# A change to a kernel

A Trainium2 kernel in raw Bass. Each change is traced through the code before it is run; then its result is given, and at the end why.

## The inputs

From the reference program:

~~~python
kernel_name = 'mk_decoder_postln_d2_seqx_r8_df1e29'
~~~

The reference program's inputs, by name, type and shape:

~~~text
x: float32 [1, 1024, 128]
ctx_1024: float32 [1, 6404, 128]
mask_BxS2_ik0: int32 [1, 6404]
L0_attn_W_qkv: float32 [384, 128]
L0_attn_W_out: float32 [128, 128]
L0_xattn_Wq: float32 [128, 128]
L0_xattn_bq: float32 [128]
L0_xattn_Wk: float32 [128, 128]
L0_xattn_bk: float32 [128]
L0_xattn_Wv: float32 [128, 128]
L0_xattn_bv: float32 [128]
L0_xattn_Wo: float32 [128, 128]
L0_xattn_bo: float32 [128]
L0_ffn_Wqkv: float32 [6, 128, 3072]
L0_ffn_q_scale: float32 [6, 64]
L0_ffn_k_scale: float32 [6, 64]
L0_ffn_Wo: float32 [6, 1024, 128]
L0_ffn_ln_g: float32 [6, 128]
L0_ffn_ln_b: float32 [6, 128]
L0_ffn_W1: float32 [6, 128, 682]
L0_ffn_b1: float32 [6, 682]
L0_ffn_W2: float32 [6, 341, 128]
L0_ffn_b2: float32 [6, 128]
L1_attn_qkv_w: float32 [384, 128]
L1_attn_q_norm_w: float32 [8]
L1_attn_q_norm_b: float32 [8]
L1_attn_k_norm_w: float32 [8]
L1_attn_k_norm_b: float32 [8]
L1_attn_proj_w: float32 [128, 128]
L1_attn_proj_b: float32 [128]
L1_xattn_Wq: float32 [128, 1024]
L1_xattn_Wk: float32 [128, 1024]
L1_xattn_Wv: float32 [128, 1024]
L1_xattn_Wo: float32 [1024, 128]
L1_xattn_bo: float32 [128]
L1_ffn_w_gate: float32 [384, 128]
L1_ffn_w_up: float32 [384, 128]
L1_ffn_w_down: float32 [128, 384]
~~~

## The kernel

This version passes the check below. Parts that the changes do not touch are left out, as marked.

~~~python
from contextlib import ExitStack
import numpy as np
import concourse.bass as bass
from concourse import mybir
F32 = mybir.dt.float32
F32R = mybir.dt.float32r
BF16 = mybir.dt.bfloat16
ALU = mybir.AluOpType
ACT = mybir.ActivationFunctionType
AX = mybir.AxisListType
P = 128
T = 1024
D = 128
NTOK = T // P
BANK = 512
EPS = 1e-5
MASKED = -1e30
KEYS = 6404
SMALL_HEADS = 16
SMALL_DIM = D // SMALL_HEADS
GROUP = 64
WIN = 32
LDIM = 64
LHEADS = 16
LINNER = LHEADS * LDIM
LPAIRS = LHEADS // 2
SPAN = P + WIN
HID = int(D * 4 * 2 / 3)
HCH = [(0, 128), (128, 128), (256, HID - 256)]
QDIM = 384
QBLOCK = 32
ROUND = 1.5 * 2.0 ** 23
def at(i, per, c):
    return c if i is None else i * per + c
class Scope:
    def __init__(self, nc, ctx, tag):
        self.nc, self.ctx, self.tag = nc, ctx, tag
        self.sems = []
        ctx.callback(self.clear_semaphores)
    def clear_semaphores(self):
        if self.sems:
            self.nc.clear_and_free_semaphores(self.sems)
            self.nc.all_engine_barrier()
    def sb(self, name, shape, dt=F32):
        return self.ctx.enter_context(self.nc.sbuf_tensor(f"{self.tag}_{name}", shape, dt))
    def ps(self, name, shape, dt=F32):
        return self.ctx.enter_context(self.nc.psum_tensor(f"{self.tag}_{name}", shape, dt))
    def sem(self, name):
        self.sems.append(self.nc.alloc_semaphore(f"{self.tag}_{name}"))
        return self.sems[-1]
class Norm:
    def __init__(self, s, name, z, out, g, psum, ready, ready_per, work=None):
        self.z, self.out, self.ones, self.eps, self.ident, self.psum = z, out, g.mean_mat, g.eps, g.ident, psum
        self.inv = s.sb(f"{name}_inv", [P, NTOK])
        self.ready, self.ready_per = ready, ready_per
        self.dev, self.sq = work or (s.sb(f"{name}_dev", [P, T]), s.sb(f"{name}_sq", [P, T]))
        self.mean_done = s.sem(f"{name}_mean_done")
        self.dev_done = s.sem(f"{name}_dev_done")
        self.sq_done = s.sem(f"{name}_sq_done")
        self.var_done = s.sem(f"{name}_var_done")
        self.std_done = s.sem(f"{name}_std_done")
        self.inv_done = s.sem(f"{name}_inv_done")
        self.spread_done = s.sem(f"{name}_spread_done")
        self.gain_done = s.sem(f"{name}_gain_done")
        self.done = s.sem(f"{name}_done")
# ... lines 66 to 81 left out
    def vector(self, dve, i=None, gain=None, shift=None):
        dve.wait_ge(self.mean_done, at(i, 1, 1))
        dve.tensor_tensor(self.dev[:], self.z[:], self.psum[:], ALU.subtract).then_inc(self.dev_done, 1)
        dve.wait_ge(self.std_done, at(i, 1, 1))
        dve.reciprocal(self.inv[:], self.inv[:]).then_inc(self.inv_done, 1)
        dve.wait_ge(self.spread_done, at(i, 1, 1))
        if gain is None:
            dve.tensor_tensor(self.out[:], self.dev[:], self.psum[:], ALU.mult).then_inc(self.done, 1)
        else:
            dve.scalar_tensor_tensor(out=self.dev[:], in0=self.dev[:], scalar=gain, in1=self.psum[:],
                                     op0=ALU.mult, op1=ALU.mult).then_inc(self.gain_done, 1)
            dve.wait_ge(self.gain_done, at(i, 1, 1))
            dve.tensor_scalar(self.out[:], self.dev[:], shift, None, ALU.add).then_inc(self.done, 1)
    def scalar(self, act, i=None):
        act.wait_ge(self.dev_done, at(i, 1, 1))
        act.activation(self.sq[:], self.dev[:], ACT.Square).then_inc(self.sq_done, 1)
        act.wait_ge(self.var_done, at(i, 1, 1))
        act.activation(self.inv[:], self.psum[:, 0:NTOK], ACT.Sqrt, bias=self.eps[:, 0:1]).then_inc(self.std_done, 1)
# ... lines 100 to 105 left out
        def _(sp):
            sp.dma_start(g.xT[:], A["xT"]).then_inc(loaded, 16)
            sp.dma_start(g.ident[:], A["ident"]).then_inc(loaded, 16)
            sp.wait_ge(loaded, 32)
        @block.vector
        def _(dve):
            dve.memset(g.mean_mat[:], 1.0 / D)
            dve.memset(g.eps[:], EPS)
def linear_attention_stage(nc, A, g):
    BUCKET = 64
    NB = T // BUCKET
# ... lines 117 to 127 left out
        sums = s.sb("sums", [P, NB, D + 1])
# ... lines 129 to 158 left out
        heads = lambda ap: ap.rearrange("p (h e) -> p h e", e=SMALL_DIM)
        @block.sync
        def _(sp):
            sp.dma_start(w_qkv[:], A["W_qkvT"]).then_inc(loaded, 16)
            sp.dma_start(w_out[:], A["W_outT"]).then_inc(loaded, 16)
            sp.dma_start(same_head[:], A["same_head"]).then_inc(loaded, 16)
# ... lines 165 to 223 left out
            def linked(ins):
                n_link[0] += 1
                ins.then_inc(link, 1)
                dve.wait_ge(link, n_link[0])
# ... lines 228 to 264 left out
def masked_attention_stage(nc, A, g):
    NCH = A["mask_rows"].shape[0]
    with ExitStack() as outer:
# ... lines 268 to 270 left out
        with ExitStack() as ctx:
# ... lines 272 to 276 left out
            place = s.sb("place", [NCH, 1])
# ... lines 278 to 285 left out
            def _(sp):
                sp.dma_start(mask[:], A["mask_rows"]).then_inc(loaded, 16)
                sp.dma_start(consts[:], A["chunk_consts"]).then_inc(loaded, 16)
            @block.tensor
            def _(pe):
                pe.wait_ge(flag_done, 1)
                pe.matmul(small[0:NCH, 0:1], consts[:, 0:NCH], flag[:], start=True, stop=True).then_inc(place_ps, 1)
                pe.wait_ge(pick_done, 1)
                pe.matmul(small2[0:1, 0:NCH], consts[:, 2 * NCH:2 * NCH + 1], pick[:], start=True, stop=True)
                pe.matmul(small2[0:1, NCH:NCH + 1], consts[:, 2 * NCH + 1:2 * NCH + 2], flag[:],
                          start=True, stop=True, skip_group_check=True).then_inc(list_ps, 1)
            @block.vector
            def _(dve):
# ... lines 299 to 302 left out
                dve.wait_ge(place_ps, 1)
                dve.tensor_copy(place[:], small[0:NCH, 0:1]).then_inc(link, 1)
                dve.wait_ge(link, 2)
                dve.tensor_scalar(pick[:], consts[:, NCH:2 * NCH], place[:, 0:1], flag[:, 0:1],
# ... lines 307 to 311 left out
        def chunk(eng, a):
            c = eng.value_load(chunk_list[0:1, bass.ds(a, 1)], min_val=0, max_val=NCH - 1)
            return c, eng.snap(c * BANK)
        small_attention_stage(nc, A, g, "L0_xattn", g.xT, count=count, chunk=chunk)
def small_attention_stage(nc, A, g, name, q_src, k_src=None, v_src=None, count=None, chunk=None):
    G, R, W = 4, 4, P // 4
    E = SMALL_DIM
    NT = BANK // P
    NS, NX = 16 * G, 8 * G
    RING = 3
    SCALE = SMALL_DIM ** -0.5
# ... lines 323 to 327 left out
    steps = [[] for _ in range(NS)]
# ... lines 329 to 341 left out
    place = {u: n for n, u in enumerate(order)}
    NU, N0 = len(order), 2 * G
    assert NU % RING == 0
    with ExitStack() as ctx:
# ... lines 346 to 369 left out
        o_raw = s.sb("o_raw", [P, 2, BANK])
        o_new = s.sb("o_new", [P, 2, NT, R, E + 1])
        o = s.sb("o", [P, NTOK, G * R, E + 1])
        inv = s.sb("inv", [P, NTOK, G * R])
# ... lines 374 to 378 left out
        ring = s.ps("ring", [P, RING, BANK])
# ... lines 380 to 382 left out
        S = {n: s.sem(n) for n in names}
# ... lines 384 to 386 left out
        def run(eng, body):
            if count:
                with eng.Fori(0, count(eng)) as a:
                    body(lambda per, c: a * per + c, keys, keys)
            else:
                for k in range(T // BANK):
                    body(lambda per, c: k * per + c, k_src[:, cols(k)], v_src[:, cols(k)])
        N_LOADED = 16 * 8
        @block.sync
        def _(sp):
            for to, part in ((w_q, "wq"), (w_k, "wk"), (w_v, "wv"), (w_o, "wo"), (w_rows, "rows"), (bias_v, "bv"),
                             (bias_o, "bo")):
                sp.dma_start(to[:], A[f"{name}_{part}"]).then_inc(S["loaded"], 16)
            sp.dma_start(split[:], A["split_rows"]).then_inc(S["loaded"], 16)
            if count:
                with sp.Fori(0, count(sp)) as a:
                    c, start = chunk(sp, a)
                    sp.wait_ge(S["keys_free"], a + 1)
                    sp.dma_start(keys[:], A["ctxT"][:, bass.ds(start, BANK)]).then_inc(S["chunk_in"], 16)
                    sp.dma_start(m_int[W:W + 1, :], A["mask_rows"][bass.ds(c, 1), :]).then_inc(S["chunk_in"], 16)
        @block.tensor
        def _(pe):
            pe.wait_ge(S["loaded"], N_LOADED)
            pe.wait_ge(S["set_up"], 2)
            for n in range(G):
                for h in range(2):
                    l = 2 * n + h
                    if l >= RING:
                        pe.wait_ge(S["ring_free"], l - RING + 1)
                    pe.matmul(ring[:, l % RING, :], w_q[:, n, :], q_src[:, cols(h)], start=True, stop=False)
                    pe.matmul(ring[:, l % RING, :], w_rows[0:1, 0, n, :], extra[0:1, :], start=False, stop=True)\
                      .then_inc(S["ring_ps"], 1)
            def body(n_, kT, vT):
                def unit(kind, n, *arg):
                    l = place[(kind, n, *arg)]
                    to = ring[:, (N0 + l) % RING, :]
                    pe.wait_ge(S["ring_free"], n_(NU, N0 + l - RING + 1))
                    if kind == "K":
                        if n == 0:
# ... lines 426 to 435 left out
                    elif kind == "M":
                        t, r = arg
                        if (t, r) == (0, 0):
                            pe.wait_ge(S["ring_free"], n_(NU, N0 + place[("K", n)] + 1))
                        last = pe.matmul(to, q_m[rows(r), n, t * P:(t + 1) * P], k_s[rows(r), n, :],
                                         start=True, stop=True)
# ... lines 442 to 448 left out
                    elif kind == "O":
                        h = arg[0]
                        pe.wait_ge(S["acc_free"], n_(2 * G, 2 * n + h + 2))
                        for m in range(4):
                            last = pe.transpose(to[:, m * P:(m + 1) * P], o_raw[:, h, m * P:(m + 1) * P], g.ident[:])
                    last.then_inc(S["ring_ps"], 1)
                def weigh(x):
                    n, h, j = x // 8, x // 4 % 2, x % 4
                    if j == 0:
                        pe.wait_ge(S["acc_free"], n_(2 * G, 2 * n + h + 1))
                        if x == 0:
                            pe.wait_ge(S["ring_free"], n_(NU, N0 + place[("V", 1)] + 1))
                    pe.wait_ge(S["exp_done"], n_(NS, 2 * x + 2))
                    for r in range(R):
                        last = pe.matmul(acc[rows(r), :], v[:, j, R * n + r, :], p[:, 2 * (x % 2) + r // 2, r % 2, :],
                                         start=(j == 0), stop=(j == NT - 1), skip_group_check=True)
                    last.then_inc(S["pv_done"], 1)
                for u in opening:
                    unit(*u)
                for i, step in enumerate(steps):
                    n, h, j, pair = i // 16, i // 8 % 2, i // 2 % 4, i % 2
                    if i % 8 == 0:
                        pe.wait_ge(S["ring_free"], n_(NU, N0 + place[("T", n, h)] + 1))
                    if i >= 2:
                        pe.wait_ge(S["exp_done"], n_(NS, i - 1))
# ... lines 474 to 496 left out
        def _(act):
            for l in range(N0):
                act.wait_ge(S["ring_ps"], l + 1)
                if l >= 2:
                    act.wait_ge(S["ring_free"], l - 1)
                act.activation(hi[:, l % 2, :], ring[:, l % RING, :], ACT.Copy).then_inc(S["hi_done"], 1)
            act.sem_inc(S["acc_free"], 1)
            def body(n_, kT, vT):
                for n in range(G):
                    l = place[("K", n)]
                    act.wait_ge(S["ring_ps"], n_(NU, N0 + l + 1))
                    act.wait_ge(S["ring_free"], n_(NU, N0) if n < 2 else n_(NU, N0 + place[("K", n - 2)] + 1))
                    act.activation(hi[:, n % 2, :], ring[:, (N0 + l) % RING, :], ACT.Copy).then_inc(S["hi_done"], 1)
                def keep(n, h):
                    act.wait_ge(S["pv_done"], n_(NX, 8 * n + 4 * h + 4))
                    if n:
                        act.wait_ge(S["ring_ps"], n_(NU, N0 + place[("O", n - 1, h)] + 1))
                    act.activation(o_raw[:, h, :], acc[:], ACT.Copy).then_inc(S["acc_free"], 1)
                for i in range(NS):
                    n = i // 16
# ... lines 517 to 531 left out
            act.wait_ge(S["attT_ps"], 1)
            act.activation(attT[:], flat(0), ACT.Copy).then_inc(S["attT_done"], 1)
            norm.scalar(act)
        @block.gpsimd
# ... lines 536 to 543 left out
            def body(n_, kT, vT):
                for n in range(G):
                    for h in range(2):
                        k = 2 * n + h
                        mine = o[:, NT * h:NT * h + NT, R * n:R * n + R, :]
                        old = factor[:, n % 2, 0, NT * h:NT * h + NT, :].unsqueeze(3).to_broadcast([P, NT, R, E + 1])
                        pool.wait_ge(S["new_done"], n_(2 * G, k + 1))
                        pool.tensor_tensor(mine, mine, old, ALU.mult).then_inc(S["o_sum"], 1)
                        pool.wait_ge(S["o_sum"], n_(4 * G, 2 * k + 1))
                        pool.tensor_tensor(mine, mine, o_new[:, h, :, :, :], ALU.add).then_inc(S["o_sum"], 1)
            run(pool, body)
        @block.vector
        def _(dve):
# ... lines 557 to 563 left out
            for l in range(N0):
                n, h = l // 2, l % 2
                dve.wait_ge(S["hi_done"], l + 1)
                dve.scalar_tensor_tensor(out=q_m[:, n, cols(h)], in0=hi[:, l % 2, :], scalar=split[:, 0:1],
                                         in1=ring[:, l % RING, :], op0=ALU.mult, op1=ALU.add)\
                   .then_inc(S["ring_free"], 1)
            def body(n_, kT, vT):
                if count:
# ... lines 572 to 576 left out
                links = 0
                def linked(ins):
                    nonlocal links
                    links += 1
                    ins.then_inc(S["link"], 1)
                    dve.wait_ge(S["link"], n_(3 * G, 1 + links))
                for l, (kind, n, *arg) in enumerate(order):
# ... lines 584 to 588 left out
                    else:
                        dve.wait_ge(S["ring_ps"], n_(NU, N0 + l + 1))
                    if kind == "V":
                        ins = dve.tensor_tensor(
# ... lines 593 to 602 left out
                    elif kind == "O":
# ... lines 604 to 609 left out
                        ins = dve.tensor_tensor(o_new[:, h, :, :, :], src, new, ALU.mult)
                    ins.then_inc(S["ring_free"], 1)
                    if kind == "O":
                        dve.wait_ge(S["ring_free"], n_(NU, N0 + l + 1))
                        dve.sem_inc(S["new_done"], 1)
                    if (kind, n) == ("K", G - 1):
                        dve.wait_ge(S["ring_free"], n_(NU, N0 + l + 1))
                        dve.sem_inc(S["keys_free"], 1)
                    negative = top_at[:, n % 2, :, 3 * E:P:W]
                    if kind == "M" and tuple(arg) == (NTOK - 1, R - 1):
                        dve.wait_ge(S["ring_free"], n_(NU, N0 + l + 1))
                        dve.tensor_scalar(negative, top[:, n % 2, :, :], -1.0, None, ALU.mult)\
                           .then_inc(S["neg_done"], 1)
# ... lines 623 to 631 left out
            run(dve, body)
            dve.reciprocal(inv[:], o[:, :, :, E]).then_inc(S["inv_done"], 1)
            dve.wait_ge(S["inv_done"], 1)
            dve.tensor_tensor(att[:].rearrange("p t (h e) -> p t h e", e=E), o[:, :, :, 0:E],
                              inv[:].unsqueeze(3).to_broadcast([P, NTOK, G * R, E]), ALU.mult)\
               .then_inc(S["att_done"], 1)
            dve.wait_ge(S["y_ps"], 1)
            dve.scalar_tensor_tensor(out=y[:], in0=flat(2), scalar=bias_o[:, 0:1], in1=g.xT[:], op0=ALU.add,
                                     op1=ALU.add).then_inc(S["y_done"], 1)
            norm.vector(dve)
def cross_attention_stage(nc, A, g):
    N, HEADS = KEYS, LHEADS
    chunks = [(c, min(BANK, N - c)) for c in range(0, N, BANK)]
    tiles = [(c, min(P, N - c)) for c in range(0, N, P)]
    NCH, NT, PER = len(chunks), len(tiles), BANK // P
    OWN = NCH - 4
    TAIL = N - OWN * BANK
    def key_at(e, lo):
        return lo if lo < OWN * BANK else lo + e * TAIL
    order = [*range(OWN, NCH), *range(OWN)]
    couples = [order[n:n + 2] for n in range(0, NCH, 2)]
    NK = len(couples)
    groups = [range(PER * c, PER * c + PER) for c in range(NT // PER)]
    groups += [range(PER * len(groups), NT - 1), range(NT - 1, NT)]
    NV, V_EARLY = len(groups), len(groups) - 3
    N_SUM = NT - 2
    class Part:
        def __init__(self, sums, fills, ends, values):
            steps = [[[], [], []] for _ in range(NT if sums else NCH + 3)]
            pre, mid, post = range(3)
            if ends:
                last = 3 if sums else 0
                steps[last + 1][post] += [("U", 0, 0)]
                steps[last + 4][post] += [("Y", 0, 0)]
            if fills and sums:
                steps[0][pre] += [("Q", 0, 0)]
                for n, couple in enumerate(couples):
                    steps[2 + 2 * n if couple[0] >= OWN else PER * couple[-1] + 5][pre] += [("K", n, 0)]
                for n in range(NCH * NTOK // 2):
                    steps[4 + n * 45 // (NCH * NTOK // 2)][mid] += [("M", order[n // 4], n % 4)]
                steps[NT - 2][post] += [("T", 0, 0)]
            elif fills:
                steps[0][pre] += [("Q", 0, 0)]
                for n, c in enumerate(order):
                    if n % 2 == 0:
                        steps[n + 1][pre] += [("K", n // 2, 0)]
                    steps[n + 2][mid] += [("M", c, m) for m in range(NTOK // 2)]
                steps[NCH + 2][mid] += [("T", 0, 0)]
            for v in values:
                at_step = min(v + 3, NCH + 1) if not sums else PER * v + 6 if v < V_EARLY else (3, 6, 9)[v - V_EARLY]
                steps[at_step][pre] += [("V", v, 0)]
            self.sums, self.fills, self.ends, self.values = sums, fills, ends, values
            self.place, self.freed, self.copied = {}, [], []
            self.steps = []
            for step in steps:
                out = []
                for items in step:
                    out.append([(len(self.place) + n, *item) for n, item in enumerate(items)])
                    for item in items:
                        self.place[item] = len(self.freed)
                        self.freed.append(item[0] != "V")
                self.steps.append(out)
            self.kinds = [item[0] for item in self.place]
            self.n = len(self.kinds)
            self.n_freed = sum(self.freed)
            self.n_copied = self.n - self.n_freed
    early, late = range(V_EARLY), range(V_EARLY, NV)
    first = Part(False, True, False, range(NV))
    head_0 = Part(True, True, False, ())
    odd = Part(True, True, True, early)
    even = Part(True, True, True, late)
    head_15 = Part(True, False, True, ())
    ending = Part(False, False, True, ())
    LOOPS = (HEADS - 2) // 2
    loop_n, loop_freed = odd.n + even.n, odd.n_freed + even.n_freed
    assert loop_n % 2 == 0
    with ExitStack() as ctx:
# ... lines 709 to 721 left out
        part = s.sb("part", [P, NTOK, NCH])
# ... lines 723 to 725 left out
        inv = s.sb("inv", [P, BANK])
        o_raw = s.sb("o_raw", [P, BANK])
# ... lines 728 to 731 left out
        ring = s.ps("ring", [P, 2, 2, BANK])
# ... lines 733 to 735 left out
        S = {n: s.sem(n) for n in names}
# ... lines 737 to 740 left out
        class Where:
            def __init__(self, part, i, head, n, freed, copied):
                self.part, self.i, self.head, self.e = part, i, head, head % 2
                self.n0, self.freed0, self.copied0 = n, freed, copied
            def heads(self, per, c):
                return at(self.i, 2 * per, self.head * per + c)
            def shown(self, k):
                return at(self.i, loop_n, self.n0 + k)
            def free(self, k):
                return at(self.i, loop_freed, self.freed0 + k)
            def filled(self, k):
                return at(self.i, NV, self.copied0 + k)
            def free_through(self, l):
                return self.free(sum(self.part.freed[:l + 1]) if l >= 0 else l + 1)
            def filled_through(self, l):
                return self.filled(l + 1 - sum(self.part.freed[:l + 1]))
        def run(eng, body):
            n, freed = first.n, first.n_freed
            body(Where(first, None, -1, 0, 0, 0))
            body(Where(head_0, None, 0, n, freed, NV))
            n, freed = n + head_0.n, freed + head_0.n_freed
            with eng.Fori(0, LOOPS) as i:
                body(Where(odd, i, 1, n, freed, NV))
                body(Where(even, i, 2, n + odd.n, freed + odd.n_freed, NV + len(early)))
            n, freed = n + LOOPS * loop_n, freed + LOOPS * loop_freed
            body(Where(head_15, None, HEADS - 1, n, freed, 0))
            body(Where(ending, None, HEADS, n + head_15.n, freed + head_15.n_freed, 0))
        @block.sync
        def _(sp):
# ... lines 770 to 780 left out
            with sp.Fori(0, LOOPS) as i:
                def fetch(to, name, n, sem):
                    sp.dma_start(to, A[name][bass.ds(n, 1), :, :].rearrange("o p n -> (o p) n")).then_inc(sem, 16)
                sp.wait_ge(S["copy_done"], i * (2 * NCH) + NCH)
                fetch(w_qk[:, 0, :], "L1_xattn_wqk", i * 2 + 2, S["w_even"])
                sp.wait_ge(S["v_done"], i * NV + NV)
                fetch(w_v[:], "L1_xattn_wv", i + 1, S["wv_loaded"])
                sp.wait_ge(S["copy_done"], i * (2 * NCH) + 2 * NCH)
                fetch(w_qk[:, 1, :], "L1_xattn_wqk", i * 2 + 3, S["w_odd"])
                sp.wait_ge(S["y_sum"], i * 2 + 2)
# ... lines 791 to 794 left out
        def _(pe):
            pe.wait_ge(S["set_up"], 2)
            def body(at_):
                part, e = at_.part, at_.e
                prev, nxt = 1 - e, 1 - e
                def item(l, kind, c, t):
# ... lines 801 to 803 left out
                    elif l >= 2 or part is not first:
                        pe.wait_ge(S["ring_free"], at_.free_through(l - 2))
                    if kind == "Q":
                        pe.wait_ge(S["w_odd" if nxt else "w_even"], at(at_.i, 16, 16 * ((at_.head + 1) // 2 + 1)))
# ... lines 808 to 817 left out
                    elif kind == "V":
                        if c == 0:
                            pe.wait_ge(S["wv_loaded"], at(at_.i, 16, 16 if part is first else 32))
                        if part is first:
                            pe.wait_ge(S["ctx_loaded"], 16 * (order.index(min(c, NCH - 1)) + 1))
                        for m, tile in enumerate(groups[c]):
                            lo, size = tiles[tile]
# ... lines 825 to 847 left out
                    elif kind == "Y":
                        pe.wait_ge(S["wo_odd" if prev else "wo_even"], at(at_.i, 16, 16 * ((at_.head - 1) // 2 + 1)))
                        pe.wait_ge(S["o_done"], at_.heads(1, 1))
                        for h in range(2):
                            half = slice(h * GROUP, (h + 1) * GROUP)
                            last = pe.matmul(ring[:, b, h, :], w_o[half, prev, :], o[half, :], start=True, stop=True)
                    last.then_inc(S["ring_ps"], 1)
                def weigh(t, e, before):
                    lo, size = tiles[t]
                    pe.wait_ge(S["exp_done"], at_.heads(2 * NT, 2 * (before + t + 1)))
                    for h in range(2):
                        last = pe.matmul(acc[h * GROUP:(h + 1) * GROUP, :], v[0:size, t, e * GROUP:(e + 1) * GROUP],
                                         p_full[0:size, t % 3, cols(h)], start=(t == 0), stop=(t == NT - 1),
                                         skip_group_check=True)
                    last.then_inc(S["pv_done"], 1)
                for j, (pre, mid, post) in enumerate(part.steps):
                    for it in pre:
                        item(*it)
                    if part.sums:
                        lo, size = tiles[j]
                        lo = key_at(e, lo)
                        if j == 0:
                            pe.wait_ge(S["copy_done"], at_.heads(NCH, NCH))
                            pe.wait_ge(S["ring_free"], at_.free(0))
                        for h in range(2):
                            n = 2 * j + h
# ... lines 874 to 883 left out
                    if part.sums and j >= 1:
                        if j == 1:
                            if at_.head:
                                pe.wait_ge(S["acc_free"], at_.heads(1, 0))
                            pe.wait_ge(S["v_done"], at(at_.i, NV, NV if at_.head <= 1 else NV + V_EARLY)
                                       if part is not head_15 else (LOOPS + 1) * NV)
                        if part is even and j == groups[V_EARLY][0] + 1:
                            pe.wait_ge(S["v_done"], at(at_.i, NV, 2 * NV))
                        weigh(j - 1, e, 0)
                    for it in post:
                        item(*it)
            run(pe, body)
            norm.tensor(pe, c=HEADS + 1)
        @block.scalar
        def _(act):
            act.wait_ge(S["set_up"], 2)
            def body(at_):
                part, e = at_.part, at_.e
                nxt = 1 - e
                hi = 0
                for j, (pre, _, _) in enumerate(part.steps):
                    copies = []
                    for l, kind, c, t in pre:
                        b = (at_.n0 + l) % 2
                        act.wait_ge(S["ring_ps"], at_.shown(l + 1))
                        if kind == "Q":
                            hi += 1
                            act.activation(q_hh[:, nxt, :].rearrange("p (a b) -> p a b", a=2), ring[:, b, :, :],
                                           ACT.Copy).then_inc(S["hi_done"], 1)
                        elif kind == "K":
                            hi += 1
                            for m, chunk in enumerate(couples[c]):
                                lo, width = chunks[chunk]
                                lo = key_at(nxt, lo)
                                half = slice(m * GROUP, (m + 1) * GROUP)
                                act.activation(k_up[GROUP:P, (2 * c + m) % 6, 0:width], ring[half, b, 0, 0:width],
                                               ACT.Copy)
                                last = act.activation(k_hl[0:GROUP, lo:lo + width], ring[half, b, 0, 0:width],
                                                      ACT.Copy)
                                copies.append((lo, width, hi))
                            last.then_inc(S["hi_done"], 1)
                        elif kind == "V":
                            if part is odd:
                                act.wait_ge(S["pv_done"], at_.heads(NT, groups[c][-1] + 1))
# ... lines 928 to 948 left out
                    if part.ends and j == 0:
                        act.wait_ge(S["pv_done"], at_.heads(NT, 0))
                        act.wait_ge(S["o_done"], at_.heads(1, 0))
                        act.activation(o_raw[:], acc[:], ACT.Copy).then_inc(S["acc_free"], 1)
                    for lo, width, n in copies:
                        act.wait_ge(S["hi_done"], at_.heads(NK + 1, NK + 1 + n))
# ... lines 955 to 959 left out
        def _(pool):
            cells = ((k_h1[GROUP:P, :], 0.0), (k_h1[GROUP:GROUP + 1, :], 1.0), (q_lm[GROUP:P, :, :], 0.0))
            for n, (ap, value) in enumerate(cells):
                if n:
                    pool.wait_ge(S["pool_set"], n)
                pool.memset(ap.bitcast(F32), value).then_inc(S["pool_set"], 1)
            pool.wait_ge(S["pool_set"], len(cells))
            pool.sem_inc(S["set_up"], 1)
        @block.vector
        def _(dve):
            dve.memset(ones[:], 1.0).then_inc(S["set_up"], 1)
            dve.wait_ge(S["set_up"], 2)
            dve.sem_inc(S["o_done"], 1)
            dve.wait_ge(S["consts"], 16)
            dve.tensor_scalar(y[:], g.xT[:], bias_o[:, 0:1], None, ALU.add).then_inc(S["y_sum"], 1)
            def body(at_):
                part_, e = at_.part, at_.e
                prev, nxt = 1 - e, 1 - e
                hi = 0
                for j, step in enumerate(part_.steps):
                    if part_.ends and j == (2 if part_.sums else 0):
                        last = tiles[NT - 1][1]
                        dve.wait_ge(S["exp_done"], at_.heads(2 * NT, 0))
                        dve.wait_ge(S["sum_done"], at_.heads(N_SUM, 0))
                        dve.tensor_tensor(p_sum[0:last, prev, :], p_sum[0:last, prev, :], p_full[0:last, (NT - 1) % 3, :],
                                          ALU.add).then_inc(S["fold_done"], 1)
                    for l, kind, c, t in [it for items in step for it in items]:
                        b = (at_.n0 + l) % 2
                        if kind == "V":
                            continue
                        if kind in "QK":
                            hi += 1
                            dve.wait_ge(S["hi_done"], at_.heads(NK + 1, NK + 1 + hi))
                        else:
                            dve.wait_ge(S["ring_ps"], at_.shown(l + 1))
                        if kind == "Q":
                            pair = lambda ap: ap.rearrange("p (a b) -> p a b", a=2)
                            ins = dve.tensor_tensor(pair(q_lm[0:GROUP, nxt, :]), ring[0:GROUP, b, :, :],
                                                    pair(q_hh[0:GROUP, nxt, :]), ALU.subtract)
                        elif kind == "K":
                            for m, chunk in enumerate(couples[c]):
                                lo, width = chunks[chunk]
                                lo = key_at(nxt, lo)
                                high = k_up[GROUP:P, (2 * c + m) % 6, 0:width] if m else k_hl[0:GROUP, lo:lo + width]
                                ins = dve.tensor_tensor(k_hl[GROUP:P, lo:lo + width],
                                                        ring[m * GROUP:(m + 1) * GROUP, b, 0, 0:width], high,
                                                        ALU.subtract)
                        elif kind == "M":
                            ins = dve.tensor_reduce(part[:, 2 * t:2 * t + 2, c], ring[:, b, :, 0:chunks[c][1]], AX.X,
                                                    ALU.max)
                        elif kind == "T":
                            ins = dve.tensor_scalar(q_lm[GROUP:GROUP + 1, nxt, :].rearrange("p (a b) -> p a b", a=2),
                                                    ring[GROUP:GROUP + 1, b, :, :], -1.0, None, ALU.mult)
                        elif kind == "U":
                            ins = dve.reciprocal(inv[:], ring[:, b, 0, :])
                        elif kind == "Y":
                            dve.wait_ge(S["y_sum"], at_.heads(1, 0))
                            dve.tensor_tensor(y[:], y[:], ring[:, b, :, :].rearrange("p a b -> p (a b)"), ALU.add)\
                               .then_inc(S["y_sum"], 1)
                            dve.wait_ge(S["y_sum"], at_.heads(1, 1))
                            ins = None
                            dve.sem_inc(S["ring_free"], 1)
                        if ins is not None:
                            ins.then_inc(S["ring_free"], 1)
                        if kind == "U":
                            dve.wait_ge(S["ring_free"], at_.free_through(l))
                            dve.wait_ge(S["acc_free"], at_.heads(1, 0))
                            dve.tensor_tensor(o[:], o_raw[:], inv[:], ALU.mult).then_inc(S["o_done"], 1)
                        if kind == "M" and (c, t) == (order[-1], NTOK // 2 - 1):
                            dve.wait_ge(S["ring_free"], at_.free_through(l))
                            dve.tensor_reduce(top[:], part[:], AX.X, ALU.max).then_inc(S["top_done"], 1)
                    if part_.sums and j >= 2:
                        dve.wait_ge(S["exp_done"], at_.heads(2 * NT, 2 * j))
                        if j == 2:
                            dve.wait_ge(S["o_done"], at_.heads(1, 1 if at_.head == 0 else 0))
                            first_in = p_full[:, 0, :]
                        else:
                            dve.wait_ge(S["sum_done"], at_.heads(N_SUM, j - 2))
                            first_in = p_sum[:, e, :]
                        dve.tensor_tensor(p_sum[:, e, :], first_in, p_full[:, (j - 1) % 3, :], ALU.add)\
                           .then_inc(S["sum_done"], 1)
            run(dve, body)
            norm.vector(dve)
def small_heads_prologue(nc, A, g):
    HD = SMALL_HEADS * 2
    with ExitStack() as ctx:
        s = Scope(nc, ctx, "pre")
        w_qk = s.sb("w_qk", [P, 2 * D])
        gain = s.sb("gain", [P, 2 * D])
        shift = s.sb("shift", [P, 2 * D])
        qk = s.sb("qk", [P, NTOK, 2 * D])
        sq = s.sb("sq", [P, NTOK, 2 * D])
        mean = s.sb("mean", [P, NTOK * HD])
        std = s.sb("std", [P, NTOK * HD])
        kmean = s.sb("kmean", [P, 1])
        qk_ps = s.ps("qk_ps", [P, 4, BANK])
        tr_ps = s.ps("tr_ps", [P, 2 * T])
        loaded = s.sem("loaded")
        qk_done = s.sem("qk_done")
        link = s.sem("link")
        dev_done = s.sem("dev_done")
        sq_done = s.sem("sq_done")
        var_done = s.sem("var_done")
# ... lines 1063 to 1066 left out
        heads = lambda ap: ap.rearrange("p t (h e) -> p (t h) e", e=SMALL_DIM)
        spread = lambda ap: ap.unsqueeze(2).to_broadcast([P, NTOK * HD, SMALL_DIM])
        @block.sync
        def _(sp):
            sp.dma_start(w_qk[:], A["L1_w_qkT"]).then_inc(loaded, 16)
            sp.dma_start(gain[:], A["L1_gain"]).then_inc(loaded, 16)
            sp.dma_start(shift[:], A["L1_shift"]).then_inc(loaded, 16)
        @block.tensor
        def _(pe):
            pe.wait_ge(loaded, 48)
            for t in range(NTOK):
                pe.matmul(qk_ps[:, t // 2, (t % 2) * 2 * D:(t % 2 + 1) * 2 * D], g.xT[:, t * P:(t + 1) * P],
                          w_qk[:], start=True, stop=True, skip_group_check=True).then_inc(qk_done, 1)
            pe.wait_ge(normed, 1)
            for a in range(2):
                for t in range(NTOK):
                    last = pe.transpose(tr_ps[:, a * T + t * P:a * T + (t + 1) * P], qk[:, t, a * D:(a + 1) * D],
                                        g.ident[:])
                last.then_inc(tr_done, 1)
        @block.scalar
        def _(act):
            act.wait_ge(dev_done, 1)
            act.activation(sq[:], qk[:], ACT.Square).then_inc(sq_done, 1)
            act.wait_ge(var_done, 1)
            act.activation(std[:], std[:], ACT.Sqrt, bias=g.eps[:, 0:1], scale=1.0 / SMALL_DIM).then_inc(std_done, 1)
        @block.vector
        def _(dve):
            n_link = [0]
            def linked(ins):
                n_link[0] += 1
                ins.then_inc(link, 1)
                dve.wait_ge(link, n_link[0])
            dve.wait_ge(qk_done, NTOK)
# ... lines 1100 to 1118 left out
def local_stage(nc, A, g):
    L = A["L0_ffn_w"].shape[0]
    with ExitStack() as ctx:
# ... lines 1122 to 1161 left out
        S = {n: s.sem(n) for n in names}
# ... lines 1163 to 1167 left out
        NP = LPAIRS
        PR = 4 * NTOK
        UN = NP // 2
        UNITS = UN * NTOK
        STEPS = 2 * UNITS
        TR = 4 + 2 * UN
        NH = len(HCH)
# ... lines 1175 to 1199 left out
        def prepare_tensor(t):
            return {-4: ([("k", t)], []), -1: ([("q", t)], []), 2: ([("v", t)], []), 3: ([("x", t)], []), 6: ([], ["k", "q"])}
        def preparing(step):
            t = step // NP + 1
            return [(u, step - NP * (u - 1)) for u in (t, t + 1) if 0 <= u < NTOK and step - NP * (u - 1) >= -4]
# ... lines 1205 to 1218 left out
        def attention(units, prepare):
            for step in range(-NP - 4, STEPS + 8):
                if step >= -1:
                    units(step)
                for t, p in preparing(step):
                    prepare(t, p)
# ... lines 1225 to 1348 left out
        def _(act):
            act.wait_ge(S["setup"], 4)
            with act.Fori(0, L) as i:
                def prepare(t, p):
                    if p in (-3, 0):
# ... lines 1354 to 1358 left out
                        act.activation(sind[:, w, :], pr[:], ACT.Square).then_inc(S["sq_done"], 1)
                        act.activation(qk[:, w, :], pr[:], ACT.Copy).then_inc(S["copy_done"], 1)
                    if p == 2:
                        act.wait_ge(S["ss_done"], i * (2 * NTOK) + (2 * t + 2))
                        act.activation(ss[:], ss[:], ACT.Sqrt).then_inc(S["root_done"], 1)
                    if p == 3:
                        act.wait_ge(S["pr_ps"], i * PR + (pr_at["v", t] + 1))
                        if t >= 3:
                            act.wait_ge(S["o_ps"], i * UNITS + UN * (t - 2))
                        act.activation(v[:, t % 3, :], pr[:], ACT.Copy).then_inc(S["v_done"], 1)
                        act.wait_ge(S["pr_ps"], i * PR + (pr_at["x", t] + 1))
                        act.activation(v_more[:, t % 3, :, :], pr[:, 0:4 * LDIM].rearrange("p (u e) -> p u e", e=LDIM),
                                       ACT.Copy).then_inc(S["v_done"], 1)
                    if p == 6:
                        for b in range(2):
# ... lines 1374 to 1381 left out
                    if p == 6:
                        for b in range(2):
                            x = tr_at["q", t, b]
                            act.wait_ge(S["tr_ps"], i * (TR * NTOK) + (x + 1))
                            act.activation(qT[:, t % 2, 4 * b:4 * b + 4, :],
                                           tr[:, x % 2, :].rearrange("p (c q) -> p c q", q=P),
                                           ACT.Copy).then_inc(S["tr_free"], 1)
                def units(step):
                    x = step // 2
# ... lines 1391 to 1394 left out
                    if step % 2 and 0 <= x < UNITS:
                        n = tr_at["p", x]
                        act.wait_ge(S["tr_ps"], i * (TR * NTOK) + (n + 1))
                        if x >= 2:
                            act.wait_ge(S["o_ps"], i * UNITS + (x - 1))
                        act.activation(pT[:, x % 2, :], tr[:, n % 2, :], ACT.Copy).then_inc(S["tr_free"], 1)
                        n = tr_at["e", x]
                        act.wait_ge(S["tr_ps"], i * (TR * NTOK) + (n + 1))
                        act.activation(pT2[:, x % 2, :], tr[:, n % 2, 0:P], ACT.Copy).then_inc(S["tr_free"], 1)
                    x = (step - 5) // 2
                    if step % 2 and 0 <= x < UNITS:
# ... lines 1406 to 1426 left out
            def make_tables(scales_before):
                pool.wait_ge(loaded["scales"], scales_before + 16)
                for n in range(4):
                    last = pool.tensor_tensor(tab[:, n, :, :], rope[:, n, :, :],
                                              scales[:, n, :].unsqueeze(1).to_broadcast([P, NTOK, LDIM]), ALU.mult)
                last.then_inc(S["tab_done"], 1)
# ... lines 1433 to 1451 left out
                def units(step):
                    x = (step - 1) // 2
                    if step % 2 and 0 <= x < UNITS:
                        pool.wait_ge(S["inv_done"], i * UNITS + (x + 1))
                        if x >= 4:
                            pool.wait_ge(S["tr_ps"], i * (TR * NTOK) + (tr_at["e", x - 4] + 1))
                        for lo, first, width in ((0, 0, P), (4 * P, P, WIN)):
                            to = weights_n[:, x % 4, lo:lo + 4 * width].rearrange("p (c k) -> p c k", c=4)
                            last = pool.tensor_tensor(to, probs[:, x % 4, :, first:first + width],
                                                      rinv[:, x % 4, :].unsqueeze(2).to_broadcast([P, 4, width]),
                                                      ALU.mult)
                        last.then_inc(S["p_done"], 1)
# ... lines 1464 to 1479 left out
            def shift_x():
                dve.tensor_copy(xs[0:64, WIN:WIN + T], g.xT[0:64, :])
                dve.tensor_copy(xs[64:P, WIN + 1:WIN + T], g.xT[64:P, 0:T - 1]).then_inc(S["xs_done"], 1)
# ... lines 1483 to 1489 left out
                    def sum_squares(w):
                        dve.wait_ge(S["sq_done"], at_n(w))
                        dve.tensor_reduce(ss[:, w, :], heads(sind[:, w, :]), AX.X, ALU.add).then_inc(S["ss_done"], 1)
                    def times_cos(w):
                        dve.wait_ge(S["copy_done"], at_n(w))
                        if t:
                            dve.wait_ge(S["tr_ps"], i * (TR * NTOK) + (tr_at["qk"[w], t - 1, 1] + 1))
                        dve.tensor_tensor(heads(cosd[:, w, :]), heads(pr[:]),
                                          tab[:, 2 * w, t, :].unsqueeze(1).to_broadcast([P, LHEADS, LDIM]), ALU.mult)\
                           .then_inc(S["cos_done"], 1)
                    def normalise(w):
                        dve.wait_ge(S["add_done"], at_n(w))
                        dve.tensor_tensor(heads(cosd[:, w, :]), heads(cosd[:, w, :]),
                                          ss[:, w, :].unsqueeze(2).to_broadcast([P, LHEADS, LDIM]), ALU.mult)\
                           .then_inc(S["rot_done"], 1)
# ... lines 1505 to 1560 left out
def quantised_stage(nc, A, g):
    NQ = QDIM // P
    with ExitStack() as ctx:
# ... lines 1564 to 1572 left out
        part = s.sb("part", [P, 2])
# ... lines 1574 to 1580 left out
        S = {n: s.sem(n) for n in names}
# ... lines 1582 to 1584 left out
        def _(sp):
            for n, name in enumerate(("q_gate", "q_up", "q_down")):
                sp.dma_start(raw[:, n * QDIM:(n + 1) * QDIM], A[name]).then_inc(S["loaded"], 16)
            sp.wait_ge(norm.done, 1)
            sp.dma_start(A["outT"], x[:]).then_inc(S["stored"], 16)
            sp.wait_ge(S["stored"], 16)
# ... lines 1591 to 1617 left out
        def _(act):
            for n in range(3):
                act.wait_ge(S["tr_ps"], n + 1)
                act.activation(wT[:, n * NQ:(n + 1) * NQ, :],
                               tr[:, 0:NQ * P].rearrange("p (c o) -> p c o", o=P), ACT.Copy).then_inc(S["wT_done"], 1)
            act.wait_ge(S["sig_in"], 1)
            act.activation(sig[:], gate[:], ACT.Sigmoid).then_inc(S["sig_done"], 1)
            norm.scalar(act)
        @block.gpsimd
        def _(pool):
            for n in range(5):
                pool.wait_ge(S["top_in"], n + 1)
                pool.partition_all_reduce(top[:], part[:, 0:1], P, bass.bass_isa.ReduceOp.max)\
                    .then_inc(S["top_done"], 1)
# ... lines 1632 to 1634 left out
            def linked(ins):
                n_link[0] += 1
                ins.then_inc(S["link"], 1)
                dve.wait_ge(S["link"], n_link[0])
            def rounded(dst, src, factor, low, high, step_size):
                linked(dve.tensor_scalar(dst, src, factor, ROUND, ALU.mult, ALU.add))
                linked(dve.tensor_scalar(dst, dst, ROUND, low, ALU.subtract, ALU.max))
                linked(dve.tensor_scalar(dst, dst, high, step_size, ALU.min, ALU.mult))
            n_top = [0]
            def act_qdq(src, dst, axis):
                dve.tensor_reduce(part[:, 0:1], src, axis, ALU.max, apply_absolute_value=True)\
                   .then_inc(S["top_in"], 1)
                n_top[0] += 1
                dve.wait_ge(S["top_done"], n_top[0])
                linked(dve.tensor_scalar(step[:, 0:1], top[:], 1.0 / 32767.0, 1e-12, ALU.mult, ALU.max))
                linked(dve.reciprocal(step[:, 1:2], step[:, 0:1]))
                rounded(dst, src, step[:, 1:2], -32768.0, 32767.0, step[:, 0:1])
# ... lines 1652 to 1714 left out
                def _(sp):
                    sp.dma_start(A["outT"], g.xT[:]).then_inc(stored, 16)
                    sp.wait_ge(stored, 16)
def layouts(x):
# ... lines 1719 to 1739 left out
    def small_heads(name, wq, bq, wk, bk, wv, bv, wo, bo):
        def thrice(w):
            w = w.reshape(-1, 4, 4, 1, SMALL_DIM)
            out = np.concatenate([np.repeat(w, 3, axis=3), np.zeros_like(w)], axis=3)
            return out.reshape(-1, 4, P).astype(np.float32)
# ... lines 1745 to 1751 left out
        a[name + "_bv"], a[name + "_bo"] = np.tile(bv, (P, 1)), col(bo)
# ... lines 1753 to 1757 left out
    for name, kind in (("L1_gain", "w"), ("L1_shift", "b")):
        a[name] = np.tile(np.concatenate([np.tile(x[f"L1_attn_{n}_norm_{kind}"], SMALL_HEADS) for n in "qk"]), (P, 1))
# ... lines 1760 to 1763 left out
    a["L1_xattn_wo2"] = np.tile(x["L1_xattn_Wo"].reshape(LHEADS, GROUP, D), (1, 2, 1))
# ... lines 1765 to 1776 left out
    inv = np.float32(1.0) / scale
# ... lines 1778 to 1783 left out
    L = x["L0_ffn_Wqkv"].shape[0]
# ... lines 1785 to 1805 left out
def kernel(**inputs):
    import concourse.bacc as bacc
    from concourse.bass_utils import run_bass_kernel_spmd
    arrays = layouts(inputs)
    nc = bacc.Bacc("TRN2", target_bir_lowering=False, num_devices=1)
    A = {k: nc.dram_tensor(f"in_{k}", v.shape, mybir.dt.from_np(v.dtype), kind="ExternalInput").ap()
         for k, v in arrays.items()}
    A["outT"] = nc.dram_tensor("outT", (D, T), F32, kind="ExternalOutput").ap()
    decoder(nc, A, "ABCDEF")
    r = run_bass_kernel_spmd(nc, [{f"in_{k}": v for k, v in arrays.items()}], core_ids=[0])
    return np.ascontiguousarray(r.results[0]["outT"].T)[None]
~~~

## The check

Each version is built for the chip and then run in the instruction-level simulator with its race detector on. The run must end, and the outputs must be finite and agree with the reference within bounds. A version can fail by a data race, a semaphore race, a deadlock, NaN or inf, wrong values, a read of memory that it has not written, or a refusal by the build. The simulator fills memory that was never written with NaN and refuses most reads of bytes that still belong to an earlier tile. The race detector takes semaphore waits and drains, with what follows from them, as order. Queue order serves between TensorE's matmuls and transposes, except in the row-tile case below; on another engine it does not order a compute instruction's write after an earlier compute instruction's read, whatever the distance. It also counts as data races, when nothing orders them, two engines on one PSUM bank and 32-partition quadrant, reads included; two matmuls from different row tiles of one tiling mode into one bank and quadrant; and two Pool instructions in which different Q7 cores both read or both write the same 16 partitions, the cores being counted from each operand's start partition. A wait on an engine's compute instruction covers its earlier compute instructions. Most reads of SBUF or PSUM bytes last written under another tensor's name are refused, padding included.

## Change 1, to the kernel above

~~~diff
--- before.py
+++ after.py
@@ -655,6 +655,7 @@
     groups += [range(PER * len(groups), NT - 1), range(NT - 1, NT)]
     NV, V_EARLY = len(groups), len(groups) - 3
     N_SUM = NT - 2
+    PIECES = 4
     class Part:
         def __init__(self, sums, fills, ends, values):
             steps = [[[], [], []] for _ in range(NT if sums else NCH + 3)]
@@ -662,11 +663,11 @@
             if ends:
                 last = 3 if sums else 0
                 steps[last + 1][post] += [("U", 0, 0)]
-                steps[last + 4][post] += [("Y", 0, 0)]
+                steps[last + 1 + PIECES + 1][post] += [("Y", 0, 0)]
             if fills and sums:
                 steps[0][pre] += [("Q", 0, 0)]
                 for n, couple in enumerate(couples):
-                    steps[2 + 2 * n if couple[0] >= OWN else PER * couple[-1] + 5][pre] += [("K", n, 0)]
+                    steps[2 + 3 * n if couple[0] >= OWN else PER * couple[-1] + 5][pre] += [("K", n, 0)]
                 for n in range(NCH * NTOK // 2):
                     steps[4 + n * 45 // (NCH * NTOK // 2)][mid] += [("M", order[n // 4], n % 4)]
                 steps[NT - 2][post] += [("T", 0, 0)]
@@ -678,8 +679,9 @@
                     steps[n + 2][mid] += [("M", c, m) for m in range(NTOK // 2)]
                 steps[NCH + 2][mid] += [("T", 0, 0)]
             for v in values:
-                at_step = min(v + 3, NCH + 1) if not sums else PER * v + 6 if v < V_EARLY else (3, 6, 9)[v - V_EARLY]
+                at_step = min(v + 3, NCH + 1) if not sums else PER * v + 7 if v < V_EARLY else (7, 11, 15)[v - V_EARLY]
                 steps[at_step][pre] += [("V", v, 0)]
+            self.fold_step = last + 1 if ends else None
             self.sums, self.fills, self.ends, self.values = sums, fills, ends, values
             self.place, self.freed, self.copied = {}, [], []
             self.steps = []
@@ -903,6 +905,10 @@
                 hi = 0
                 for j, (pre, _, _) in enumerate(part.steps):
                     copies = []
+                    if part.ends and j == part.fold_step + 1:
+                        l = part.place[("U", 0, 0)]
+                        act.wait_ge(S["ring_ps"], at_.shown(l + 1))
+                        act.activation(inv[:], ring[:, (at_.n0 + l) % 2, 0, :], ACT.Copy).then_inc(S["inv_done"], 1)
                     for l, kind, c, t in pre:
                         b = (at_.n0 + l) % 2
                         act.wait_ge(S["ring_ps"], at_.shown(l + 1))
@@ -983,9 +989,13 @@
                         dve.wait_ge(S["sum_done"], at_.heads(N_SUM, 0))
                         dve.tensor_tensor(p_sum[0:last, prev, :], p_sum[0:last, prev, :], p_full[0:last, (NT - 1) % 3, :],
                                           ALU.add).then_inc(S["fold_done"], 1)
+                    if part_.ends and j == part_.fold_step + 1:
+                        dve.wait_ge(S["inv_done"], at_.heads(PIECES + 1, -PIECES))
+                        dve.wait_ge(S["ring_free"], at_.free_through(part_.place[("U", 0, 0)] - 1))
+                        dve.sem_inc(S["ring_free"], 1)
                     for l, kind, c, t in [it for items in step for it in items]:
                         b = (at_.n0 + l) % 2
-                        if kind == "V":
+                        if kind in "UV":
                             continue
                         if kind in "QK":
                             hi += 1
@@ -1010,8 +1020,6 @@
                         elif kind == "T":
                             ins = dve.tensor_scalar(q_lm[GROUP:GROUP + 1, nxt, :].rearrange("p (a b) -> p a b", a=2),
                                                     ring[GROUP:GROUP + 1, b, :, :], -1.0, None, ALU.mult)
-                        elif kind == "U":
-                            ins = dve.reciprocal(inv[:], ring[:, b, 0, :])
                         elif kind == "Y":
                             dve.wait_ge(S["y_sum"], at_.heads(1, 0))
                             dve.tensor_tensor(y[:], y[:], ring[:, b, :, :].rearrange("p a b -> p (a b)"), ALU.add)\
@@ -1021,10 +1029,6 @@
                             dve.sem_inc(S["ring_free"], 1)
                         if ins is not None:
                             ins.then_inc(S["ring_free"], 1)
-                        if kind == "U":
-                            dve.wait_ge(S["ring_free"], at_.free_through(l))
-                            dve.wait_ge(S["acc_free"], at_.heads(1, 0))
-                            dve.tensor_tensor(o[:], o_raw[:], inv[:], ALU.mult).then_inc(S["o_done"], 1)
                         if kind == "M" and (c, t) == (order[-1], NTOK // 2 - 1):
                             dve.wait_ge(S["ring_free"], at_.free_through(l))
                             dve.tensor_reduce(top[:], part[:], AX.X, ALU.max).then_inc(S["top_done"], 1)
@@ -1038,6 +1042,13 @@
                             first_in = p_sum[:, e, :]
                         dve.tensor_tensor(p_sum[:, e, :], first_in, p_full[:, (j - 1) % 3, :], ALU.add)\
                            .then_inc(S["sum_done"], 1)
+                    if part_.ends and 1 <= j - part_.fold_step <= PIECES:
+                        quarter = slice((j - part_.fold_step - 1) * P, (j - part_.fold_step) * P)
+                        dve.reciprocal(inv[:, quarter], inv[:, quarter]).then_inc(S["inv_done"], 1)
+                    if part_.ends and j == part_.fold_step + PIECES:
+                        dve.wait_ge(S["inv_done"], at_.heads(PIECES + 1, 0))
+                        dve.wait_ge(S["acc_free"], at_.heads(1, 0))
+                        dve.tensor_tensor(o[:], o_raw[:], inv[:], ALU.mult).then_inc(S["o_done"], 1)
             run(dve, body)
             norm.vector(dve)
 def small_heads_prologue(nc, A, g):
~~~

### Trace

1. Hunks, in order.
 - `PIECES = 4` is a new constant.
 - `Y` moves from `last + 4` to `last + 1 + PIECES + 1`. The second head-ahead `K` moves from step 4 to step 5 (`2 + 3 * n`).
 - Early `V` moves from 4v+6 to 4v+7, and late `V` from (3, 6, 9) to (7, 11, 15). `fold_step` is stored.
 - ScalarE: a Copy of U's bank `ring[:, b, 0, :]` into `inv`, incrementing `S["inv_done"]`.
 - VectorE: a wait on `inv_done`, then a bare `ring_free` increment. `U` is skipped in the item loop, and its reciprocal and the old `o` product are removed.
 - VectorE: four in-place reciprocals on column quarters of `inv`, then the `o` product.

2. Constants. KEYS = 6404 gives NCH = 13, NT = 51, OWN = 9, order = 9..12, 0..8. The couples are (9,10), (11,12), (0,1), (2,3), (4,5), (6,7), (8), so NK = 7. Groups: 12 of four tiles, then 48..49, then 50. NV = 14 and V_EARLY = 11.

3. Are the step indices in range? With sums: `last` = 3, U at 4, Y at 9, early V at 7..47, late V at 7, 11, 15, all below 51. Without sums (`ending`): 16 steps, `last` = 0, U at 1, Y at 6. `last` is undefined when `ends` is false, but `last + 1 if ends else None` does not evaluate it. All four new step tests begin with `part.ends and` or `part_.ends and`, so `None + 1` is never computed.

4. Does reordering disturb the ring parity or the counts? The item set per part is unchanged, so `n`, `n_freed` and `loop_n` stay, and the assert keeps its value. At a part boundary `free_through(-2)` gives `free(-1)`, which assumes that the last two items of the previous part were freed by VectorE. For `odd`: V10 at 47 pre, M number 50 at 4 + 50*45//52 = 47, M number 51 at 48, T at 49. The last two are M and T, both freed. `even` ends the same way.

5. K1 at step 5. M numbers 8..15 use chunks 11 and 12. Number 8 sits at 4 + 360//52 = 10, five steps after K1. K0 stays at step 2 and its first M at step 4. K2 is at 4*1+5 = 9, so K order and the `hi` count hold. The `k_up` slots of K1 are 2 and 3; K4 uses them next at 4*5+5 = 25. The target tail is the other head's copy through `key_at(nxt, lo)`, so a later write meets no current reader.

6. V moved. Early group v replaces tiles 4v..4v+3. ScalarE waits `at_.heads(NT, groups[c][-1] + 1)`, that is tile 4v+3, which TensorE weighs at step 4v+4, ahead of V's matmuls at 4v+7. No cycle arises. The last early group lands at 47; `even` waits NV + V_EARLY at its step 1, and the odd part must have issued V10 by then, as it has. Late group 11 covers tiles 44..47; the reader waits at j == 45 for `2 * NV`, while the last V is at step 15. These waits still precede their readers.

7. The `inv_done` count. Each ends part adds one from ScalarE and four from VectorE. Head 1: VectorE waits 5*1-4 = 1, then reaches 5 and waits `heads(5, 0)` = 5. Head 2 waits 6, then 10. Head 3 is `odd` with i = 1: 10*1 + 5 - 4 = 11, then 15. Head 15 waits 71 and 75, head 16 waits 76 and 80. Could another increment meet the first wait? VectorE has waited for 5(h-1) at the previous product, so only ScalarE can supply the next one. ScalarE's own increment follows its `o_done` wait at step 0, which follows that product. The order is complete.

8. Who may still be reading `inv` when ScalarE overwrites it? The reader is the previous product. ScalarE at j == 0 executes `act.wait_ge(S["o_done"], at_.heads(1, 0))`: head 1 meets the initial 1, and head 2 needs 2, posted by head 1's product. The Copy comes at step 5 (2 in `ending`), after that wait. `o_raw` is guarded by the same line.

9. Is the PSUM read ordered against TensorE? ScalarE waits `ring_ps` at `shown(l + 1)` for U. The slot's next writer needs U's release. VectorE issues it only after `inv_done` 5h-4, hence after the Copy, and after `free_through(U - 1)`, hence after older VectorE reads. In `head_15` and `ending` U has index 0, so this becomes `free(0)`, the count already reached. The bare increment precedes every step 5 item on VectorE, so ring order is kept. VectorE no longer reads U itself, and its reads of other items in that slot are ordered with the Copy: TensorE writes U only after the slot's earlier item is released, and the slot's next item waits for U's release.

10. Can the new waits close a cycle? Step 4: M0, M1, then U. Step 5: K1 needs M1's slot, M2 needs U's slot. U's release needs ScalarE at the top of its step 5, which needs step 4 exponentials and U's matmul. VectorE reached its fold at step 2, before U. TensorE waiting at M2 holds nothing ScalarE needs for the Copy, since ScalarE runs it before the K1 item. VectorE's step 4 sum needs only tiles 0..3. The wait is met.

11. Y. TensorE's Y at step 9 post waits `o_done` h+1. VectorE posts it at the end of its step 8, after exponentials of tiles 0..7. Their scores precede TensorE's step 9. In `ending` the product is at 5 and Y at 6. `o` itself is overwritten only after VectorE handled the previous Y, whose `ring_ps` wait covers TensorE's reads.

12. The four reciprocals. The quarters are columns 0:128 up to 384:512, at steps 5..8 (2..5 in `ending`), each inverted once. All follow the `inv_done` wait; they read and write disjoint columns, and the product waits for all five counts. This wait matters because, as the Trainium skill's VectorE page states, the drain does not make a same-engine read after write safe. ScalarE reading PSUM and writing SBUF is legal, and `inv` is [P, BANK] like the U bank. `acc_free` is still waited before `o_raw` is read.

13. Is `S["inv_done"]` defined? `names` for this stage is in lines left out and the diff does not alter it. Whether it already carries that name is not shown; it remains an open risk of a build refusal. The hidden waits in TensorE's U item and ScalarE's exponentials are not shown either.

14. Weighing. The riskiest new access is ScalarE's Copy from U's ring bank into `inv`. Its read is closed by `dve.wait_ge(S["inv_done"], at_.heads(PIECES + 1, -PIECES))` ahead of the release, and its write by the `o_done` wait at step 0. No printed line yields a race, cycle or wrong value. The arithmetic is the same reciprocal on the same numbers. The forecast is a pass, with the unseen `names` tuple as the main doubt.

Verdict before the run: it passes the check (chance of passing: 80 in 100).

### Result

The version passed the check.

## Why change 1 passed

A near version failed with a semaphore race:

~~~text
SemaphoreRace: DVE (I-16773) increments semaphore 110:xat_ring_free from 126 to 127 and is not ordered after PE (I-11257)'s wait for it >= 126, which can be met by DVE (I-16760) (incremented it to 126) and also by this update: on hardware the wait may pass after either.
~~~

From that version to this one:

~~~diff
--- before.py
+++ after.py
@@ -992,4 +992,5 @@
                     if part_.ends and j == part_.fold_step + 1:
                         dve.wait_ge(S["inv_done"], at_.heads(PIECES + 1, -PIECES))
+                        dve.wait_ge(S["ring_free"], at_.free_through(part_.place[("U", 0, 0)] - 1))
                         dve.sem_inc(S["ring_free"], 1)
                     for l, kind, c, t in [it for items in step for it in items]:
~~~

The weakest place is U's release on VectorE, now a bare `dve.sem_inc(S["ring_free"], 1)`. Before the change, the reciprocal's own `then_inc` made that release on completion. The rule comes from the PSUM page of the Trainium skill: a sequencer-only semaphore instruction waits only for earlier instructions to be dispatched, so it can fire while a reduce is in flight.

The message's numbers fit `odd` at head 1. `first` and `head_0` free 61 items each, giving 122. Q, K0, M0 and M1 then bring 126, and U brings 127. TensorE's K1 at step 5 waits `free_through(l - 2)`, which is M1's 126.

U's matmul needs only M0's 125. ScalarE's Copy, and so `inv_done`, can therefore finish before M1's `tensor_reduce`, and the step 4 sum does not wait for that reduce either. In the near version the bare increment could itself supply 126. That is the reported race; the message does not label the items, but the count matches exactly. K1 could then overwrite the slot that M1 was still reading.

`dve.wait_ge(S["ring_free"], at_.free_through(part_.place[("U", 0, 0)] - 1))` requires 126 first, so the bare increment can only make 127. Waiting on `inv_done` cannot replace it. A chip run of either version is not run.

The trace in hindsight. The forecast was right. Step 9 decided it by citing both waits before the release, but it used the `free_through` wait only for "older VectorE reads". It never asked whether the bare increment could meet TensorE's wait for M1's count, 126. Step 14 credited the `inv_done` wait alone as ahead of the release, and the near version kept that wait and still raced. Step 10 had the needed order M0, M1, U, K1 without drawing this from it. Step 13 rested on the left-out `names`; the pass settles that `inv_done` exists. The hidden U and exponential waits gave no failure in the simulator.

To carry over. When a completion-attached increment becomes a bare `sem_inc` on a semaphore that earlier engine instructions also raise, check that it is ordered after those increments, as by a wait for their full count, or after each wait that counts them without it; a wait on another engine's semaphore may give neither.
